# A change to a kernel

A Trainium2 kernel in raw Bass. Each change is traced through the code before it is run; then its result is given, and at the end why.

## The inputs

The reference program's inputs, by name, type and shape:

~~~text
L0_attn_x: float32 [8, 1024, 512]
L0_attn_W_in: float32 [512, 2048]
L0_attn_conv_w: float32 [1024, 1, 4]
L0_attn_conv_b: float32 [1024]
L0_attn_W_x: float32 [1024, 33]
L0_attn_A_log: float32 [1024, 16]
L0_attn_D_param: float32 [1024]
L0_attn_dt_bias: float32 [1024]
L0_attn_W_out: float32 [1024, 512]
L0_ffn_w_gate: float32 [1408, 512]
L0_ffn_w_up: float32 [1408, 512]
L0_ffn_w_down: float32 [512, 1408]
~~~

## The kernel

This version passes the check below. Parts that the changes do not touch are left out, as marked.

~~~python
from contextlib import ExitStack
import concourse.bass as bass
from concourse import mybir
F32 = mybir.dt.float32
F32R = mybir.dt.float32r
I32 = mybir.dt.int32
ALU = mybir.AluOpType
ACT = mybir.ActivationFunctionType
# ... lines 9 to 14 stand in the diff
EPS = 1e-5
def ident_build(pool, ident, zeroed, ready):
    pool.memset(ident[:, :], 0.0).then_inc(zeroed, 1)
    pool.wait_ge(zeroed, 1)
    pool.affine_select(out=ident[:, :], in_=ident[:, :], compare_op=ALU.not_equal, fill=1.0,
                       base=0, pattern=[[-1, P]], channel_multiplier=1).then_inc(ready, 1)
class Step:
    def __init__(self, q, p):
        self.q, self.p = q, p
    @staticmethod
    def number(i):
        return Step(i // 4, i % 4)
    def plus(self, d):
        return Step(self.q + (self.p + d) // 4, (self.p + d) % 4) if (self.p + d) // 4 else Step(self.q, self.p + d)
    def exists(self, count):
        return not isinstance(self.q, int) or 0 <= 4 * self.q + self.p < count
    def named(self):
        return not isinstance(self.q, int) or self.q >= 0
    def at(self, per, off):
        return self.q * (4 * per) + (self.p * per + off)
    def of_parity(self):
        return self.q * 2 + (self.p // 2 + 1)
class Quant:
# ... lines 38 to 40 left out
    def buffers(self, n, width):
        def turn(ring):
            return ring[n.p % len(ring)]
        top, scale, recip = (turn(self.small)[:, r, 0:width // QB] for r in range(3))
        return top, scale, recip, turn(self.t)[:, 0:width], turn(self.m)[:, 0:width]
    def scales(self, dve, src, width, n):
        top, scale, recip, _, _ = self.buffers(n, width)
# ... lines 48 to 53 left out
        dve.tensor_scalar(scale, top, 1.0 / 6.0, 1e-12, ALU.mult, ALU.max).then_inc(self.scaled, 1)
        dve.wait_ge(self.scaled, n.at(4, 2))
        dve.reciprocal(recip, scale).then_inc(self.scaled, 1)
        dve.wait_ge(self.scaled, n.at(4, 3))
        dve.tensor_scalar(recip, recip, TIES_DOWN, None, ALU.mult).then_inc(self.scaled, 1)
    def normalise(self, pool, src, width, n):
        _, _, recip, t, _ = self.buffers(n, width)
        pool.wait_ge(self.scaled, n.at(4, 4))
        pool.tensor_tensor(t.rearrange("p (b k) -> p b k", k=QB), src.rearrange("p (b k) -> p b k", k=QB),
                           recip.unsqueeze(2).broadcast_to([P, width // QB, QB]), ALU.mult).then_inc(self.normed, 1)
    def scales_beside_round(self, dve, src, width, n, width_before, before):
        top, scale, recip, _, _ = self.buffers(n, width)
        _, _, _, t, m = self.buffers(before, width_before)
        dve.tensor_reduce(top, src.rearrange("p (b k) -> p b k", k=QB), AX.X, ALU.max,
                          apply_absolute_value=True).then_inc(self.scaled, 1)
        dve.wait_ge(self.normed, before.at(1, 1))
# ... lines 70 to 75 left out
        dve.tensor_scalar(scale, top, 1.0 / 6.0, 1e-12, ALU.mult, ALU.max).then_inc(self.scaled, 1)
        dve.wait_ge(self.rounded, before.at(4, 1))
        dve.tensor_scalar(m, m, 1.0, MAGIC, ALU.max, ALU.mult).then_inc(self.rounded, 1)
        dve.wait_ge(self.scaled, n.at(4, 2))
        dve.reciprocal(recip, scale).then_inc(self.scaled, 1)
        dve.wait_ge(self.rounded, before.at(4, 2))
        dve.tensor_tensor(t, t, m, ALU.add).then_inc(self.rounded, 1)
        dve.wait_ge(self.scaled, n.at(4, 3))
        dve.tensor_scalar(recip, recip, TIES_DOWN, None, ALU.mult).then_inc(self.scaled, 1)
        dve.wait_ge(self.rounded, before.at(4, 3))
        dve.tensor_tensor(t, t, m, ALU.subtract).then_inc(self.rounded, 1)
    def round(self, dve, width, n):
# ... lines 88 to 92 left out
        dve.tensor_scalar(m, m, 1.0, MAGIC, ALU.max, ALU.mult).then_inc(self.rounded, 1)
        dve.wait_ge(self.rounded, n.at(4, 2))
        dve.tensor_tensor(t, t, m, ALU.add).then_inc(self.rounded, 1)
        dve.wait_ge(self.rounded, n.at(4, 3))
        dve.tensor_tensor(t, t, m, ALU.subtract).then_inc(self.rounded, 1)
    def scale_back(self, pool, out, width, n):
        _, scale, _, t, _ = self.buffers(n, width)
        pool.wait_ge(self.rounded, n.at(4, 4))
        pool.tensor_tensor(out.rearrange("p (b k) -> p b k", k=QB), t.rearrange("p (b k) -> p b k", k=QB),
                           scale.unsqueeze(2).broadcast_to([P, width // QB, QB]), ALU.mult).then_inc(self.quantised, 1)
def phase_w(nc, ctx, w_gate, w_up, w_down, conv_w, gu, wd, ident, tap_d):
    H, I = w_gate.shape[1], w_gate.shape[0]
    NI, NH = I // P, H // P
    def sb(name, shape, dt=F32):
        return ctx.enter_context(nc.sbuf_tensor(name, shape, dt))
    def sem(name):
        return ctx.enter_context(nc.semaphore(name))
# ... lines 110 to 114 left out
    ND, KC = tap_d.shape[0], tap_d.shape[2]
    taps, diag = sb("w_taps", [P, ND, KC]), [sb(f"w_diag{p}", [P, KC, P]) for p in range(2)]
    turned = [ctx.enter_context(nc.psum_tensor(f"w_turned{p}", [P, 4, P], F32)) for p in range(4)]
    zeroed, ident_ready = sem("w_zeroed"), sem("w_ident")
    loaded = [sem(f"w_loaded{p}") for p in range(3)]
    q_sems = [sem(f"w_{n}") for n in ("scaled", "normed", "rounded", "quantised")]
    normed, quantised = q_sems[1], q_sems[3]
    w_turned, w_hi, w_lo = sem("w_turned"), sem("w_hi"), sem("w_lo")
    taps_loaded, diag_set, diag_stored = sem("taps_loaded"), sem("diag_set"), [sem(f"diag_stored{p}") for p in range(2)]
# ... lines 124 to 131 left out
    def _(sp):
        for s, (src, width, _, _) in enumerate(steps):
# ... lines 134 to 139 left out
            if s >= 8 and s - 8 < ND:
# ... lines 141 to 143 left out
        for p in range(2):
            sp.wait_ge(diag_stored[p], 16 * (ND // 2))
# ... lines 146 to 183 left out
    def _(act):
        for g in range(len(groups)):
# ... lines 186 to 188 left out
            if g < ND:
# ... lines 190 to 193 left out
                for k in range(KC):
                    nc.scalar.activation(diag[g % 2][:, k, :], ident[:, :], ACT.Copy,
                                         scale=taps[:, g, k:k + 1]).then_inc(diag_set, 1)
# ... lines 197 to 207 left out
def phase_a(nc, ctx, x, gu, wd, ident, res, xnt):
    T, H = x.shape
    I = gu[0].shape[2] // 2
# ... lines 211 to 215 left out
    NJ, NT = len(JS), len(TG)
    def sb(name, shape, dt=F32):
        return ctx.enter_context(nc.sbuf_tensor(name, shape, dt))
    def psum(name, shape):
        return ctx.enter_context(nc.psum_tensor(name, shape, F32))
    def sem(name):
        return ctx.enter_context(nc.semaphore(name))
# ... lines 223 to 234 left out
    gate = [psum(f"gate{p}", [P, 512]) for p in range(2)]
    up = [psum(f"up{p}", [P, 512]) for p in range(2)]
    turn = [psum(f"turn{p}", [P, 4, P]) for p in range(2)]
    down = [psum(f"down{p}", [P, 512]) for p in range(2)]
    half_set = sem("half_set")
    x_loaded = [sem(f"x_loaded{p}") for p in range(2)]
    ln_vec, rstd_ready = sem("ln_vec"), sem("rstd_ready")
    qx_sems, qh_sems = ([sem(f"{q}_{n}") for n in ("scaled", "normed", "rounded", "quantised")] for q in ("qx", "qh"))
    x_turned, xnt_copied, xq_hi, xq_lo = sem("x_turned"), sem("xnt_copied"), sem("xq_hi"), sem("xq_lo")
    xnt_stored = sem("xnt_stored")
    gu_done, sg_ready, h_ready = sem("gu_done"), sem("sg_ready"), sem("h_ready")
    h_turned, hq_hi, hq_lo = sem("h_turned"), sem("hq_hi"), sem("hq_lo")
    down_done, res_ready = sem("down_done"), sem("res_ready")
    res_stored, rt_loaded = ([sem(f"{s}{p}") for p in range(2)] for s in ("res_stored", "rt_loaded"))
# ... lines 249 to 293 left out
    def _(dve):
        nc.vector.memset(half[:, :], -0.5).then_inc(half_set, 1)
        def norm(t):
# ... lines 297 to 302 left out
            nc.vector.tensor_scalar(rstd[:, 0:1], mv[:, 1:2], EPS, None, ALU.add).then_inc(ln_vec, 1)
# ... lines 304 to 307 left out
            nc.vector.tensor_scalar(xn[:, :], xt[t.p % 2][:, :], mv[:, 0:1], rstd[:, 1:2],
                                    ALU.subtract, ALU.mult).then_inc(ln_vec, 1)
            dve.wait_ge(ln_vec, t.at(4, 4))
            q_x.scales(nc.vector, xn[:, :], H, t)
        def multiply(t, j):
# ... lines 313 to 317 left out
            nc.vector.tensor_tensor(h[t.p][:, a:b], up[bank][:, 0:b - a], sg[bank][:, 0:b - a],
                                    ALU.mult).then_inc(h_ready, 1)
# ... lines 320 to 330 left out
        def part(t):
            after, before, done = t.plus(1), t.plus(-1), t.plus(-3)
            has_h = t.plus(-2).exists(TILES)
            if done.exists(TILES):
                dve.wait_ge(rt_loaded[done.p % 2], done.of_parity() * 16)
                dve.wait_ge(down_done, done.at(1, 1))
                nc.vector.tensor_tensor(rt[done.p % 2][:, :], down[done.p % 2][:, :], rt[done.p % 2][:, :],
                                        ALU.add).then_inc(res_ready, 1)
            if before.exists(TILES):
                dve.wait_ge(h_ready, before.at(NJ, NJ))
                q_h.scales(nc.vector, h[before.p][:, :], I, before)
# ... lines 342 to 354 left out
            if before.exists(TILES):
                q_h.round(nc.vector, I, before)
# ... lines 357 to 362 left out
    def _(pool):
        pool.wait_ge(half_set, 1)
        def part(t):
            after, before = t.plus(1), t.plus(-1)
            if before.exists(TILES):
                q_h.normalise(nc.gpsimd, h[before.p][:, :], I, before)
# ... lines 369 to 375 left out
            if before.exists(TILES):
                q_h.scale_back(nc.gpsimd, h[before.p][:, :], I, before)
        over_tiles(pool, part, 1, 1)
    @block.scalar
    def _(act):
        def silu(t, j):
# ... lines 382 to 394 left out
        def part(t):
            after = t.plus(1)
            has_h = t.plus(-2).exists(TILES)
            if t.exists(TILES):
                silu(t, 0)
# ... lines 400 to 402 left out
            if t.exists(TILES):
                silu(t, 1)
# ... lines 405 to 412 left out
            if t.exists(TILES):
                silu(t, 2)
# ... lines 415 to 420 left out
    def _(pe):
# ... lines 422 to 443 left out
        def turn_h(t, g):
            two = t.plus(-2)
            if g == 0:
                pe.wait_ge(q_h.quantised, two.at(1, 1))
            if g == 2:
                pe.wait_ge(hq_lo, two.at(NT, 1))
            elif t.exists(TILES):
                pe.wait_ge((xnt_copied, xq_lo)[g], t.at(1, 1))
            else:
                pe.wait_ge(hq_lo, two.at(NT, g - 1))
            turn_blocks(turn[turn_bank(t, g)], h[two.p], *TG[g]).then_inc(h_turned, 1)
        def turn_x(t, k):
            after, two = t.plus(1), t.plus(-2)
            pe.wait_ge(*((ln_vec, after.at(4, 4)), (q_x.quantised, after.at(1, 1)))[k])
            if two.exists(TILES):
                pe.wait_ge(hq_lo, two.at(NT, 2 + k))
# ... lines 460 to 462 left out
        def part(t):
            after, two = t.plus(1), t.plus(-2)
            if t.exists(TILES):
                gate_up(t, 0)
            if two.exists(TILES):
# ... lines 468 to 471 left out
            if two.exists(TILES):
# ... lines 473 to 479 left out
            if two.exists(TILES):
                if two.plus(-2).exists(TILES):
                    pe.wait_ge(res_ready, two.plus(-2).at(1, 1))
                pe.wait_ge(hq_lo, two.at(NT, NT))
                split_product(down[two.p % 2][:, :], [
                    ([hqt[s][:, k, :] for s in range(2)], [wd[s][:, k, :] for s in range(2)])
                    for k in range(NI)]).then_inc(down_done, 1)
        over_tiles(pe, part, 1, 2)
class Chunk:
    def __init__(self, q, r):
        self.q, self.r = q, r
    @property
    def c(self):
        return self.q * 2 + self.r
    @property
    def second(self):
        return self.r % 2 == 1
    def plus(self, d):
        return Chunk(self.q, self.r + d)
    def exists(self, count):
# ... lines 500 to 506 stand in the diff
    DI, NS = A_log.shape
    D = W_out.shape[1]
    ND, GD, NT, KC = DI // P, 4, CL // P, conv_w.shape[2]
# ... lines 510 to 516 stand in the diff
    def psum(name, shape):
        return ctx.enter_context(nc.psum_tensor(name, shape, F32))
    def sem(name):
        return ctx.enter_context(nc.semaphore(name))
    w_in, w_out = sb("w_in", [P, KH, 2 * DI]), sb("w_out", [P, ND, D])
    w_x_raw = sb("w_x_raw", [P, ND, NR])
    w_x = sb("w_x", [P, ND, NR])
    tap_bias, dtb, dpar = sb("tap_bias", [P, ND]), sb("dtb", [P, ND]), sb("dpar", [P, ND])
    a_neg = sb("a_neg", [P, ND, NS])
    tap_diag = [sb(f"tap_diag{p}", [P, KC, P]) for p in range(2)]
    xb = [sb(f"xb{p}", [P, KC - 1 + CL]) for p in range(2)]
    xs = [sb(f"xs{p}", [P, CL]) for p in range(2)]
    x_in, x_z = sb("x_in", [P, KH, CL]), sb("x_z", [P, KH, CL])
    xc = sb("xc", [P, ND, CL])
    halo = sb("halo", [P, ND, KC - 1])
    dt = [sb(f"dt{g}", [P, GD, CL]) for g in range(2)]
    u = [sb(f"u{g}", [P, GD, CL]) for g in range(2)]
    acc = [sb(f"acc{g}", [P, NT, GW]) for g in range(2)]
    v = [sb(f"v{p}", [P, GD, CL]) for p in range(2)]
    h = [sb(f"hs{p}", [P, GD, CL]) for p in range(2)]
    b_rep = [sb(f"b_rep{p}", [P, CL]) for p in range(4)]
    dt_rep = sb("dt_rep", [P, CL])
    ssm_sb = sb("ssm_sb", [NR, CL])
    c_now, c_next = sb("c_now", [P, NT, NS]), sb("c_next", [P, NT, NS])
    carry = sb("carry", [P, NS, ND])
# ... lines 542 to 548 stand in the diff
        sem(s) for s in ("small_loaded", "w_in_x_loaded", "w_in_z_loaded", "w_out_loaded"))
    a_exp, w_set = sem("a_exp"), sem("w_set")
    x_in_loaded, x_z_loaded = sem("x_in_loaded"), sem("x_z_loaded")
    ip_done, ip_copied, cv_done, cv_copied = sem("ip_done"), sem("ip_copied"), sem("cv_done"), sem("cv_copied")
    halo_kept, xc_ready, tap_loaded = sem("halo_kept"), sem("xc_ready"), [sem(f"tap_loaded{p}") for p in range(2)]
    ssm_done, ssm_copied, ssm_stored, dt_rep_loaded = (sem(s) for s in ("ssm_done", "ssm_copied", "ssm_stored", "dt_rep_loaded"))
    ct_done, ct_copied, c_set = sem("ct_done"), sem("ct_copied"), sem("c_set")
    sp_ops, relu_set, dt_ready, u_ready = sem("sp_ops"), sem("relu_set"), sem("dt_ready"), sem("u_ready")
    xs_ready, xd_done, acc_set = sem("xs_ready"), sem("xd_done"), sem("acc_set")
    z_done, z_copied, z_ready, y2_ready = sem("z_done"), sem("z_copied"), sem("z_ready"), sem("y2_ready")
# ... lines 559 to 564 stand in the diff
          (17, "wo", 1, 0), (21, "ip", 3), (24, "cv", 2), (27, "wo", 1, 1), (30, "yt", 1, 2), (31, "cv", 3),
          (34, "xd", 1, 0), (35, "ip", 4), (38, "yt", 1, 3), (39, "wo", 1, 2), (42, "xd", 1, 1), (43, "ip", 5),
          (47, "wo", 1, 3), (50, "xd", 1, 2), (51, "xd", 1, 3), (52, "cv", 4), (54, "ip", 6), (58, "cv", 5),
          (60, "ip", 7), (64, "cv", 6), (66, "z", 0, 0), (70, "cv", 7), (72, "z", 0, 1), (76, "z", 0, 2),
          (79, "z", 0, 3), (83, "ssm"), (89, "yt", 0, 0), (90, "yt", 0, 1), (91, "wo", 0, 0), (95, "ct"),
          (95, "wo", 0, 1), (99, "yt", 0, 2), (100, "xd", 0, 0), (101, "wo", 0, 2), (104, "yt", 0, 3),
          (105, "xd", 0, 1), (106, "wo", 0, 3), (109, "xd", 0, 2), (111, "z", 1, 0), (114, "z", 1, 1),
          (118, "xd", 0, 3), (119, "z", 1, 2), (122, "z", 1, 3)]
    UNITS = {"ip": KH, "cv": KC, "z": KH, "wo": GD, "ssm": ND, "xd": 1, "yt": 1, "ct": 1}
    units_at = [[] for _ in range(4 * SLOTS)]
    place, room = 0, 1
    for i, part_ in enumerate(MM):
        for unit in range(UNITS[part_[1]]):
            while room == 0 or place < part_[0]:
                place += 1
                room = (4 * (place + 1)) // 3 - (4 * place) // 3
# ... lines 581 to 608 stand in the diff
               31: [("sp", 0, 2), ("sp", 0, 3), ("du", 0, 2), ("du", 0, 3)]}
    SP_AT = {2: [("load", 1, 0), ("load", 1, 1)], 5: [("tap", 2)], 7: [("tap", 3)], 8: [("store", 1, 0)],
             9: [("store", 1, 1), ("load", 1, 2)], 10: [("tap", 4), ("load", 1, 3)], 11: [("tap", 5)], 13: [("store", 1, 2)],
             15: [("store", 1, 3)], 16: [("tap", 6)], 17: [("tap", 7), ("x_in",)], 19: [("tap", 0)],
             20: [("load", 0, 0), ("load", 0, 1)], 21: [("tap", 1)], 23: [("ssm",)], 25: [("store", 0, 0)],
             26: [("store", 0, 1), ("load", 0, 2)], 27: [("load", 0, 3)], 28: [("store", 0, 2)], 29: [("store", 0, 3)],
             31: [("x_z",)]}
    def bank_of(*task):
        return next(n for n, m in enumerate(MM) if m[1:] == task) % 2
# ... lines 618 to 624 stand in the diff
        return c
    def wait(eng, sem_, value):
        if not isinstance(value, int) or value > 0:
            eng.wait_ge(sem_, value)
    def over_chunks(eng, part):
        for r in (-1, 0, 1):
            part(Chunk(0, r))
        with eng.Fori(1, NC // 2 - 1) as q:
            part(Chunk(q, 0))
            part(Chunk(q, 1))
        for r in (0, 1, 2):
            part(Chunk(NC // 2 - 1, r))
    def copied_out(c, task):
        what, args = task[1], task[2:]
        o = whose(c, what, args[0] if args else None)
        if what == "ip":
            return o, ip_copied, o.at(ND, args[0] + 1)
        if what == "cv":
            return o, cv_copied, o.at(ND, args[0] + 1)
        if what in ("ssm", "ct"):
            return o, (ssm_copied if what == "ssm" else ct_copied), o.at(1, 1)
        return o, {"yt": yt_copied, "wo": added, "xd": acc_set, "z": z_copied}[what], o.at(8, 4 * args[0] + args[1] + 1)
    def token_rows(dram, c, t):
        start = c.at(CL, t * P)
# ... lines 649 to 651 left out
    def _(sp):
        w_in_rows = W_in.rearrange("(k p) n -> p k n", p=P)
        for dest, src in ((tap_bias[:, :], conv_b.rearrange("(k p) -> p k", p=P)),
                          (dtb[:, :], dt_bias.rearrange("(k p) -> p k", p=P)),
                          (dpar[:, :], D_param.rearrange("(k p) -> p k", p=P)),
                          (a_neg[:, :, :], A_log.rearrange("(k p) n -> p k n", p=P)),
                          (w_x_raw[:, :, :], W_x.rearrange("(k p) n -> p k n", p=P))):
            sp.dma_start(dest, src, allow_slow_non_contiguous=True).then_inc(small_loaded, 16)
        sp.dma_start(w_in[:, :, 0:DI], w_in_rows[:, :, 0:DI]).then_inc(w_in_x_loaded, 16)
        def chunk_of(dram, c):
            return dram[c.c] if isinstance(c.q, int) else dram[bass.ds(c.c, 1)].rearrange("o p k t -> (o p) k t")
        def ssm_rows(c, a, b):
            return (ssm_d[c.c, a:b, :] if isinstance(c.q, int) else
                    ssm_d[bass.ds(c.c, 1), a:b, :].rearrange("o r t -> (o r) t"))
        def load_taps(o, i):
            wait(sp, cv_done, o.at(ND, i - 1))
            sp.dma_start(tap_diag[i % 2][:, :, :], tap_d[i]).then_inc(tap_loaded[i % 2], 16)
        sp.dma_start(x_in[:, :, :], chunk_of(xnt, Chunk(0, 0))).then_inc(x_in_loaded, 16)
        for i in range(2):
            load_taps(Chunk(0, 0), i)
# ... lines 672 to 678 stand in the diff
            sp.dma_start(b_rep[k % 4][:, :], ssm_rows(c, row, row + 1).broadcast_to([P, CL])).then_inc(b_loaded[k % 4], 16)
        def move(c, what, *args):
            o = whose(c, what, *args[:1])
            if what == "tap":
                i, = args
                o = c.plus(1 if i >= 2 else 2)
                if o.exists(NC):
                    load_taps(o, i)
            elif what == "x_in":
                o = c.plus(2)
                if o.exists(NC):
                    wait(sp, ip_done, o.at(ND, 0))
                    sp.dma_start(x_in[:, :, :], chunk_of(xnt, o)).then_inc(x_in_loaded, 16)
            elif what == "x_z":
                o = c.plus(1)
                if o.exists(NC):
                    wait(sp, z_done, o.at(8, 0))
                    sp.dma_start(x_z[:, :, :], chunk_of(xnt, o)).then_inc(x_z_loaded, 16)
            elif what == "ssm":
                if o.exists(NC):
                    wait(sp, u_ready, o.at(8, 0))
# ... lines 700 to 702 left out
                    sp.dma_start(dt_rep[:, :], ssm_rows(o, 2 * NS, NR).broadcast_to([P, CL])).then_inc(dt_rep_loaded, 16)
            elif o.exists(NC):
# ... lines 705 to 709 left out
                    wait(sp, added, o.at(8, 4 * g + t + 1))
                    sp.dma_start(token_rows(out if g else res, o, t), rt[t % 2][:, :]).then_inc(rt_stored[t % 2], 16)
        def part(c):
            for k in range(SLOTS):
                for what in SP_AT.get(k, ()):
                    move(c, *what)
                if k + 3 < SLOTS:
                    if c.exists(NC):
                        load_b(c, k + 3)
                elif c.plus(1).exists(NC):
                    load_b(c.plus(1), k + 3 - SLOTS)
        over_chunks(sp, part)
        for p in range(2):
# ... lines 723 to 737 stand in the diff
                return
            if what == "y2":
                wait(pool, z_ready, o.at(4, 2 * g + j // 2 + 1))
                wait(pool, summed, o.at(128, 64 * g + 61 + j))
                nc.gpsimd.tensor_tensor(sz[:, j, :], acc[g][:, j, :], sz[:, j, :], ALU.mult).then_inc(y2_ready, 1)
            elif what == "sp":
                wait(pool, sp_ops, o.at(16, 8 * g + 7 + j // 2))
                wait(pool, relu_set, o.at(8, 4 * g + j + 1))
                nc.gpsimd.tensor_tensor(dt[g][:, j, :], dt[g][:, j, :], u[g][:, j, :], ALU.add).then_inc(dt_ready, 1)
            else:
                wait(pool, xc_ready, o.at(ND, GD * g + j + 1))
                wait(pool, dt_ready, o.at(8, 4 * g + j + 1))
                nc.gpsimd.tensor_tensor(u[g][:, j, :], dt[g][:, j, :], xc[:, GD * g + j, :], ALU.mult).then_inc(u_ready, 1)
        def part(c):
            for k in range(SLOTS):
                if c.exists(NC):
                    drive(c, k)
                for what in POOL_AT.get(k, ()):
                    extra(c, *what)
        over_chunks(pool, part)
# ... lines 758 to 763 stand in the diff
            if not o.exists(NC):
                return
            if what == "ip":
                i = args[0]
                x, made = xb[i % 2], mm[bank_of("ip", i)]
# ... lines 769 to 775 stand in the diff
                nc.scalar.activation(x[:, KC - 1:], made[:, :], ACT.Copy).then_inc(ip_copied, 1)
                return
            if what == "cv":
                i = args[0]
                if i % GD == 0:
                    g = i // GD
                    wait(act, u_ready, o.at(8, 4 * g - 4))
                    wait(act, xs_ready, o.at(8, 4 * g - 4))
                    wait(act, ssm_done, o.at(1, 0))
                wait(act, cv_done, o.at(ND, i + 1))
                nc.scalar.activation(xc[:, i, :], mm[bank_of("cv", i)][:, :], ACT.Copy).then_inc(cv_copied, 1)
                return
            if what == "silu_xc":
                i = args[0]
                wait(act, cv_copied, o.at(ND, i + 1))
                nc.scalar.activation(xc[:, i, :], xc[:, i, :], ACT.Silu, bias=tap_bias[:, i:i + 1]).then_inc(xc_ready, 1)
                return
            if what in ("ssm", "ct"):
                if what == "ssm":
                    wait(act, ssm_stored, o.at(16, 0))
                    wait(act, ssm_done, o.at(1, 1))
                    nc.scalar.activation(ssm_sb[:, :], mm[bank_of("ssm")][0:NR, :], ACT.Copy).then_inc(ssm_copied, 1)
                else:
                    wait(act, c_set, o.at(1, 0))
                    wait(act, ct_done, o.at(1, 1))
                    nc.scalar.activation(c_next[:, :, :], mm[bank_of("ct")][:, 0:NT * NS].rearrange("p (t s) -> p t s", t=NT),
# ... lines 802 to 807 stand in the diff
                nc.scalar.activation(two, two, ACT.Silu).then_inc(z_ready, 1)
                return
            t = args[1]
            if what == "z":
                wait(act, yt_done, o.at(8, 4 * g))
                wait(act, z_done, o.at(8, 4 * g + t + 1))
                nc.scalar.activation(sz[:, t, :], mm[bank_of("z", g, t)][:, :], ACT.Copy).then_inc(z_copied, 1)
            elif what == "xs":
                i = GD * g + t
                wait(act, xc_ready, o.at(ND, i + 1))
                wait(act, xd_done, o.at(ND, i - 1))
                nc.scalar.activation(xs[t % 2][:, :], xc[:, i, :], ACT.Copy, scale=dpar[:, i:i + 1]).then_inc(xs_ready, 1)
            elif what == "xd":
                wait(act, y2_ready, o.at(8, 4 * g - 4))
                wait(act, xd_done, o.at(8, 4 * g + t + 1))
                nc.scalar.activation(acc[g][:, :, t * P:(t + 1) * P],
                                     mm[bank_of("xd", g, t)][:, :].rearrange("p (t d) -> p t d", t=NT),
                                     ACT.Copy).then_inc(acc_set, 1)
            elif what == "yt":
                wait(act, wo_done, o.at(8, 4 * g + t - 1))
                wait(act, yt_done, o.at(8, 4 * g + t + 1))
                nc.scalar.activation(yt[t % 2][:, :, :], mm[bank_of("yt", g, t)][:, :].rearrange("p (j d) -> p j d", j=GD),
                                     ACT.Copy).then_inc(yt_copied, 1)
            elif what == "abs":
                wait(act, decay_ready, o.at(128, 64 * g - 64))
                wait(act, dt_rep_loaded, o.at(16, 16))
                nc.scalar.activation(dt[g][:, t, :], dt_rep[:, :], ACT.Abs,
# ... lines 835 to 841 stand in the diff
            else:
                two = dt[g][:, 2 * t:2 * t + 2, :]
                if what == "exp":
                    wait(act, sp_ops, o.at(16, 8 * g + 2 * t + 2))
                    nc.scalar.activation(two, two, ACT.Exp, scale=-1.0).then_inc(sp_ops, 1)
                else:
                    wait(act, sp_ops, o.at(16, 8 * g + 5 + t))
# ... lines 849 to 865 stand in the diff
                    if kept.exists(NC) and not kept.second:
# ... lines 867 to 872 stand in the diff
        dve.wait_ge(small_loaded, 80)
        dve.wait_ge(a_exp, 1)
        nc.vector.tensor_scalar(a_neg[:, :, :], a_neg[:, :, :], -1.0, None, ALU.mult).then_inc(w_set, 1)
# ... lines 876 to 881 stand in the diff
                wait(dve, rt_loaded[t % 2], o.at(64, 32 * g + 16 * (t // 2) + 16))
# ... lines 883 to 901 stand in the diff
            if s == 0:
                wait(dve, acc_set, c.at(8, 4 * g + 4))
                if g == 0 and t == 0:
                    wait(dve, c_set, c.at(1, 1))
            else:
                wait(dve, summed, c.at(128, n - 3))
            wait(dve, turned, c.at(128, n + 1))
            nc.vector.scalar_tensor_tensor(out=acc[g][:, t, :], in0=ht[n % 2][:, :, :].rearrange("p j d -> p (j d)"),
                                           scalar=c_now[:, t, s:s + 1], in1=acc[g][:, t, :],
# ... lines 911 to 922 stand in the diff
                for what in DVE_AT.get(n, ()):
                    extra(c, *what)
        over_chunks(dve, part)
    @block.tensor
    def _(pe):
        pe.wait_ge(w_in_x_loaded, 16)
        def products(c, n, unit):
            task = MM[n]
            what, args = task[1], task[2:]
            o = whose(c, what, *(args[:1] if what not in ("ip", "cv") else ()))
            if not o.exists(NC):
                return
            if unit == 0:
                for back in range(n - 2, -len(MM) - 1, -2):
                    owner, sem_, value = copied_out(c if back >= 0 else c.plus(-1), MM[back % len(MM)])
                    if owner.exists(NC):
                        wait(pe, sem_, value)
                        break
            bank, first, last = mm[n % 2], unit == 0, unit == UNITS[what] - 1
            if what == "ip":
                i, k = args[0], unit
                if first:
                    wait(pe, x_in_loaded, o.at(16, 16))
                made, done = nc.tensor.matmul(bank[:, :], w_in[:, k, i * P:(i + 1) * P], x_in[:, k, :],
                                              start=first, stop=last), ip_done
            elif what == "cv":
                i, k = args[0], unit
                if first:
                    wait(pe, tap_loaded[i % 2], o.at(64, 16 * (i // 2) + 16))
                    wait(pe, ip_copied, o.at(ND, i + 1))
                tap = KC - 1 - k
                skip = 0 if o.second else k
                made, done = nc.tensor.matmul(bank[:, skip:], tap_diag[i % 2][:, tap, :], xb[i % 2][:, tap + skip:tap + CL],
                                              start=first, stop=last), cv_done
            elif what == "z":
                (g, t), k = args, unit
                if first:
# ... lines 960 to 962 left out
                made, done = nc.tensor.matmul(bank[:, :], x_z[:, k, t * P:(t + 1) * P],
                                              w_in[:, k, DI + g * GW:DI + (g + 1) * GW],
                                              start=first, stop=last), z_done
            elif what == "ssm":
                if first and isinstance(c.q, int) and c.c == -1:
                    pe.wait_ge(w_set, 4)
                wait(pe, xc_ready, o.at(ND, unit + 1))
                made, done = nc.tensor.matmul(bank[0:NR, :], w_x[:, unit, :], xc[:, unit, :],
                                              start=first, stop=last), ssm_done
            elif what == "ct":
                wait(pe, ssm_copied, o.at(1, 1))
                for t in range(NT):
                    made, done = nc.tensor.matmul(bank[:, t * NS:(t + 1) * NS], ssm_sb[0:NS, t * P:(t + 1) * P],
                                                  ident[0:NS, 0:NS], start=True, stop=True), ct_done
            elif what == "xd":
                g, j = args
                wait(pe, xs_ready, o.at(ND, GD * g + j + 1))
                for t in range(NT):
                    made, done = nc.tensor.transpose(bank[:, t * P:(t + 1) * P], xs[j % 2][:, t * P:(t + 1) * P],
                                                     ident[:, :]), xd_done
            elif what == "yt":
                g, t = args
                wait(pe, y2_ready, o.at(8, 4 * g + t + 1))
                for j in range(GD):
                    made, done = nc.tensor.transpose(bank[:, j * P:(j + 1) * P], sz[:, t, j * P:(j + 1) * P],
                                                     ident[:, :]), yt_done
            else:
                (g, t), j = args, unit
                if first:
                    if isinstance(c.q, int) and c.c == 0 and (g, t) == (0, 0):
                        pe.wait_ge(w_out_loaded, 16)
                    wait(pe, yt_copied, o.at(8, 4 * g + t + 1))
                made, done = nc.tensor.matmul(bank[:, :], yt[t % 2][:, j, :], w_out[:, GD * g + j, :],
                                              start=first, stop=last), wo_done
            if last:
# ... lines 998 to 1004 stand in the diff
            last.then_inc(turned, 1)
        def part(c):
            for n in range(4 * SLOTS):
                before, m = (c, n - 4) if n >= 4 else (c.plus(-1), n + 4 * SLOTS - 4)
                if before.exists(NC):
                    turn_states(before, m)
                for i, unit in units_at[n]:
                    products(c, i, unit)
        over_chunks(pe, part)
def program(nc, x, W_in, conv_w, conv_b, W_x, A_log, D_param, dt_bias, W_out, w_gate, w_up, w_down, out):
    T, H = x.shape
    I = w_gate.shape[0]
    CL = 512
    res = nc.dram_tensor("res_d", [T, H], F32, kind="Internal").ap()
    xnt = nc.dram_tensor("xnt_d", [T // CL, P, H // P, CL], F32, kind="Internal").ap()
    ssm = nc.dram_tensor("ssm_d", [T // CL, 2 * A_log.shape[1] + 1, CL], F32, kind="Internal").ap()
    tap = nc.dram_tensor("tap_d", [conv_w.shape[0] // P, P, conv_w.shape[2], P], F32, kind="Internal").ap()
    with ExitStack() as whole:
# ... lines 1023 to 1030 left out
        with ExitStack() as ctx:
            phase_b(nc, ctx, xnt, res, ssm, tap, ident, out, W_in, conv_w, conv_b, W_x, A_log, D_param, dt_bias, W_out)
# ... lines 1033 to 1050 left out
~~~

## The check

Each version is built for the chip and then run in the instruction-level simulator with its race detector on. The run must end, and the outputs must be finite and agree with the reference within bounds. A version can fail by a data race, a semaphore race, a deadlock, NaN or inf, wrong values, a read of memory that it has not written, or a refusal by the build. The simulator fills memory that was never written with NaN and refuses most reads of bytes that still belong to an earlier tile.

## Change 1, to the kernel above

~~~diff
--- before.py
+++ after.py
@@ -9,6 +9,7 @@
 AX = mybir.AxisListType
 P = 128
 QB = 16
+EXP_LN = "natural_log_exp_and_others"
 EXPONENT = 0x7F800000
 MAGIC = 1.5 * 2.0 ** 22
 TIES_DOWN = 1.0 - 2.0 ** -23
@@ -500,7 +501,7 @@
         return not isinstance(self.q, int) or 0 <= self.c < count
     def at(self, per, off):
         return self.q * (2 * per) + (self.r * per + off)
-    def in_firsts(self, per, off):
+    def in_halves(self, per, off):
         return self.q * per + (self.r // 2 * per + off)
 def phase_b(nc, ctx, xnt, res, ssm_d, tap_d, ident, out, W_in, conv_w, conv_b, W_x, A_log, D_param, dt_bias, W_out):
     NC, KH, CL = xnt.shape[0], xnt.shape[2], xnt.shape[3]
@@ -510,7 +511,6 @@
     NR = 2 * NS + 1
     GW = GD * P
     SLOTS = 2 * NS
-    LAG = 5
     assert ND == 2 * GD and NT == 4 and D == CL and GW == 512 and KC == 4
     def sb(name, shape, dt=F32):
         return ctx.enter_context(nc.sbuf_tensor(name, shape, dt))
@@ -542,7 +542,8 @@
     sz = sb("sz", [P, NT, GW])
     yt = [sb(f"yt{p}", [P, GD, P]) for p in range(2)]
     rt = [sb(f"rtb{p}", [P, D]) for p in range(2)]
-    decay = [psum(f"decay{p}", [P, CL]) for p in range(4)]
+    a_first, carried_in = sb("a_first", [P, 2, NS]), sb("carried_in", [P, 2, NS])
+    decay = [psum(f"decay{p}", [P, 2, CL]) for p in range(2)]
     ht = [psum(f"ht{p}", [P, GD, P]) for p in range(2)]
     mm = [psum(f"mm{p}", [P, 512]) for p in range(2)]
     small_loaded, w_in_x_loaded, w_in_z_loaded, w_out_loaded = (
@@ -559,6 +560,8 @@
     yt_done, yt_copied, wo_done, added = sem("yt_done"), sem("yt_copied"), sem("wo_done"), sem("added")
     rt_loaded, rt_stored = ([sem(f"{s}{p}") for p in range(2)] for s in ("rtb_loaded", "rtb_stored"))
     b_loaded = [sem(f"b_loaded{p}") for p in range(4)]
+    gap_set, a_first_ready, carried_in_ready, v_made = (
+        sem(s) for s in ("gap_set", "a_first_ready", "carried_in_ready", "v_made"))
     v_ready, decay_ready, scanned, turned, summed, carried = (
         sem(s) for s in ("v_ready", "decay_ready", "scanned", "turned", "summed", "carried"))
     MM = [(0, "ip", 0), (4, "ip", 1), (7, "cv", 0), (10, "yt", 1, 0), (11, "ip", 2), (14, "cv", 1), (17, "yt", 1, 1),
@@ -581,28 +584,28 @@
             units_at[place].append((i, unit))
             room -= 1
     assert len(MM) % 2 == 0 and room >= 0
-    ACT_AT = {4: [("silu_z", 1, 0), ("silu_z", 1, 1)],
+    ACT_AT = {4: [("silu_z", 1, 0)],
               6: [("ip", 0), ("abs", 1, 0)], 7: [("abs", 1, 1)], 8: [("abs", 1, 2)], 9: [("ip", 1), ("abs", 1, 3)],
-              10: [("exp", 1, 0)], 12: [("cv", 0), ("relu", 1, 0)],
+              10: [("exp", 1, 0), ("silu_z", 1, 1)], 12: [("cv", 0), ("relu", 1, 0)],
               13: [("yt", 1, 0), ("relu", 1, 1), ("exp", 1, 1)], 16: [("ip", 2), ("relu", 1, 2), ("relu", 1, 3)],
               19: [("cv", 1)], 20: [("yt", 1, 1)], 21: [("ln", 1, 0), ("ln", 1, 1)], 26: [("ip", 3)], 28: [("xs", 1, 0)],
-              29: [("cv", 2)], 30: [("xs", 1, 1)], 33: [("yt", 1, 2)], 36: [("cv", 3)], 37: [("xd", 1, 0)],
-              38: [("silu_xc", 0), ("silu_xc", 1), ("silu_xc", 2), ("silu_xc", 3)], 39: [("xs", 1, 2)],
-              40: [("ip", 4)], 41: [("yt", 1, 3)], 42: [("xs", 1, 3)], 45: [("xd", 1, 1)],
+              24: [("silu_xc", 0), ("silu_xc", 1)], 29: [("cv", 2)], 30: [("xs", 1, 1)], 33: [("yt", 1, 2)], 36: [("cv", 3)], 37: [("xd", 1, 0)],
+              38: [("silu_xc", 2), ("silu_xc", 3)], 39: [("xs", 1, 2)],
+              40: [("ip", 4), ("a_first", 1)], 41: [("yt", 1, 3)], 42: [("xs", 1, 3)], 45: [("xd", 1, 1)],
               48: [("ip", 5)], 53: [("xd", 1, 2)], 54: [("xd", 1, 3)], 57: [("cv", 4)], 60: [("ip", 6)],
-              63: [("cv", 5)], 66: [("ip", 7)], 69: [("cv", 6)], 72: [("z", 0, 0)], 75: [("cv", 7)],
-              76: [("silu_xc", 4), ("silu_xc", 5), ("silu_xc", 6), ("silu_xc", 7)], 78: [("z", 0, 1)],
-              81: [("z", 0, 2)], 87: [("z", 0, 3), ("silu_z", 0, 0), ("silu_z", 0, 1)], 92: [("ssm",), ("yt", 0, 0)],
+              63: [("cv", 5)], 66: [("ip", 7)], 68: [("silu_xc", 4), ("silu_xc", 5)], 69: [("cv", 6)], 72: [("z", 0, 0)], 75: [("cv", 7)],
+              77: [("silu_xc", 6), ("silu_xc", 7)], 78: [("z", 0, 1)],
+              81: [("z", 0, 2)], 82: [("silu_z", 0, 0)], 87: [("z", 0, 3), ("silu_z", 0, 1)], 92: [("ssm",), ("yt", 0, 0)],
               93: [("yt", 0, 1)], 96: [("xs", 0, 0)], 97: [("abs", 0, 0)],
               98: [("ct",), ("xs", 0, 1), ("abs", 0, 1)], 99: [("abs", 0, 2)], 100: [("abs", 0, 3)],
               102: [("yt", 0, 2), ("exp", 0, 0)], 103: [("xd", 0, 0), ("exp", 0, 1)], 105: [("xs", 0, 2)],
               107: [("yt", 0, 3), ("relu", 0, 0)], 108: [("xd", 0, 1)], 109: [("ln", 0, 0), ("ln", 0, 1)],
               110: [("xs", 0, 3)], 111: [("relu", 0, 1)], 112: [("xd", 0, 2)], 113: [("relu", 0, 2)],
               114: [("relu", 0, 3)], 116: [("z", 1, 0)], 120: [("z", 1, 1)], 121: [("xd", 0, 3)], 124: [("z", 1, 2)],
-              127: [("z", 1, 3)]}
+              126: [("a_first", 0)], 127: [("z", 1, 3)]}
     DVE_AT = {21: [("add", 1, 0)], 29: [("add", 1, 1)], 42: [("add", 1, 2)], 50: [("add", 1, 3)],
               94: [("add", 0, 0)], 99: [("add", 0, 1)], 104: [("add", 0, 2)], 109: [("add", 0, 3)]}
-    POOL_AT = {1: [("y2", 1, 0), ("y2", 1, 1)], 2: [("y2", 1, 2), ("y2", 1, 3)],
+    POOL_AT = {2: [("y2", 1, 0), ("y2", 1, 1)], 4: [("y2", 1, 2), ("y2", 1, 3)],
                6: [("sp", 1, 0), ("sp", 1, 1), ("du", 1, 0), ("du", 1, 1)], 8: [("sp", 1, 2), ("du", 1, 2)],
                9: [("sp", 1, 3), ("du", 1, 3)], 22: [("y2", 0, 0), ("y2", 0, 1)], 23: [("y2", 0, 2), ("y2", 0, 3)],
                29: [("sp", 0, 0), ("du", 0, 0)], 30: [("sp", 0, 1), ("du", 0, 1)],
@@ -618,7 +621,7 @@
     def whose(c, what, g=None):
         if what in ("ip", "cv", "ssm", "ct", "silu_xc"):
             return c.plus(1)
-        if what in ("abs", "exp", "ln", "relu", "sp", "du", "xs", "xd"):
+        if what in ("abs", "exp", "ln", "relu", "sp", "du", "xs", "xd", "a_first"):
             return c if g == 1 else c.plus(1)
         if what in ("wo", "yt", "y2", "silu_z", "add", "load", "store"):
             return c.plus(-1) if g == 1 else c
@@ -672,7 +675,7 @@
         sp.dma_start(w_in[:, :, DI:2 * DI], w_in_rows[:, :, DI:2 * DI]).then_inc(w_in_z_loaded, 16)
         sp.dma_start(w_out[:, :, :], W_out.rearrange("(k p) n -> p k n", p=P)).then_inc(w_out_loaded, 16)
         def load_b(c, k):
-            wait(sp, v_ready, c.at(128, 4 * (k - 4) + 4))
+            wait(sp, v_ready, c.at(64, 2 * (k - 4) + 2))
             if k % 4 == 0 or k < 3:
                 wait(sp, ssm_stored, c.at(16, 16))
             row = NS + k % NS
@@ -723,15 +726,35 @@
             sp.wait_ge(rt_stored[p], 64 * NC)
     @block.gpsimd
     def _(pool):
+        def enter(c, g):
+            wait(pool, v_ready, c.at(64, 32 * g))
+            wait(pool, a_first_ready, c.in_halves(4, 2 * g + 2))
+            if g == 0:
+                wait(pool, carried, c.in_halves(2 * NS, NS))
+            else:
+                wait(pool, carried, c.in_halves(2 * NS, 2 * NS))
+            odd = carry[:, :, GD * g:GD * g + GD].rearrange("p s (q two) -> p two q s", two=2)[:, 1]
+            nc.gpsimd.tensor_tensor(carried_in[:, :, :], a_first[:, :, :], odd, ALU.mult).then_inc(carried_in_ready, 1)
         def drive(c, k):
-            g = k // NS
-            for j in range(GD):
-                if j == 0:
+            g, s = k // NS, k % NS
+            if c.second and s == 0:
+                enter(c, g)
+            for q in range(2):
+                if q == 0:
                     wait(pool, b_loaded[k % 4], c.at(128, 16 * (k // 4) + 16))
-                if k % NS == 0:
-                    wait(pool, u_ready, c.at(8, 4 * g + j + 1))
-                wait(pool, scanned, c.at(128, 4 * (k - 2) + j + 1))
-                nc.gpsimd.tensor_tensor(v[k % 2][:, j, :], u[g][:, j, :], b_rep[k % 4][:, :], ALU.mult).then_inc(v_ready, 1)
+                if s == 0:
+                    wait(pool, u_ready, c.at(8, 4 * g + 2 * q + 2))
+                wait(pool, scanned, c.at(64, 2 * (k - 2) + q + 1))
+                two = v[k % 2][:, 2 * q:2 * q + 2, :]
+                made = nc.gpsimd.tensor_tensor(two, u[g][:, 2 * q:2 * q + 2, :],
+                                               b_rep[k % 4][:, :].unsqueeze(1).broadcast_to([P, 2, CL]), ALU.mult)
+                if c.second:
+                    made.then_inc(v_made, 1)
+                    wait(pool, carried_in_ready, c.in_halves(2, g + 1))
+                    wait(pool, v_made, c.in_halves(64, 2 * k + q + 1))
+                    first = v[k % 2][:, 2 * q + 1, 0:1]
+                    made = nc.gpsimd.tensor_tensor(first, first, carried_in[:, q, s:s + 1], ALU.add)
+                made.then_inc(v_ready, 1)
         def extra(c, what, g, j):
             o = whose(c, what, g)
             if not o.exists(NC):
@@ -758,6 +781,7 @@
     @block.scalar
     def _(act):
         act.wait_ge(small_loaded, 80)
+        nc.scalar.preload_act_table_set(EXP_LN)
         nc.scalar.activation(a_neg[:, :, :], a_neg[:, :, :], ACT.Exp).then_inc(a_exp, 1)
         def extra(c, what, *args):
             o = whose(c, what, *(args[:1] if what not in ("ip", "cv", "silu_xc") else ()))
@@ -769,7 +793,7 @@
                 wait(act, cv_done, o.at(ND, i - 1))
                 wait(act, ip_done, o.at(ND, i + 1))
                 if o.second:
-                    wait(act, halo_kept, o.in_firsts(ND, i + 1))
+                    wait(act, halo_kept, o.in_halves(ND, i + 1))
                     nc.scalar.activation(x[:, 0:KC - 1], halo[:, i, :], ACT.Copy)
                 else:
                     nc.scalar.activation(halo[:, i, :], made[:, CL - KC + 1:CL], ACT.Copy).then_inc(halo_kept, 1)
@@ -802,6 +826,15 @@
                                          ACT.Copy).then_inc(ct_copied, 1)
                 return
             g = args[0]
+            if what == "a_first":
+                if o.second:
+                    wait(act, dt_ready, o.at(8, 4 * g + 4))
+                    wait(act, carried_in_ready, o.in_halves(2, g))
+                    for q in range(2):
+                        j = 2 * q + 1
+                        nc.scalar.activation(a_first[:, q, :], a_neg[:, GD * g + j, :], ACT.Exp,
+                                             scale=dt[g][:, j, 0:1]).then_inc(a_first_ready, 1)
+                return
             if what == "silu_z":
                 two = sz[:, 2 * args[1]:2 * args[1] + 2, :]
                 wait(act, z_copied, o.at(8, 4 * g + 2 * args[1] + 2))
@@ -835,7 +868,7 @@
                                      bias=dtb[:, GD * g + t:GD * g + t + 1]).then_inc(sp_ops, 1)
             elif what == "relu":
                 if t == 0:
-                    wait(act, v_ready, o.at(128, 64 * g - 64))
+                    wait(act, v_ready, o.at(64, 32 * g - 32))
                     wait(act, dt_rep_loaded, o.at(16, 16))
                 nc.scalar.activation(u[g][:, t, :], dt_rep[:, :], ACT.Relu,
                                      bias=dtb[:, GD * g + t:GD * g + t + 1]).then_inc(relu_set, 1)
@@ -849,17 +882,19 @@
                     nc.scalar.activation(two, two, ACT.Ln, bias=1.0).then_inc(sp_ops, 1)
         def keep_states(c, k):
             g, s = k // NS, k % NS
-            wait(act, scanned, c.at(128, 4 * k + 4))
+            wait(act, scanned, c.at(64, 2 * k + 2))
             nc.scalar.activation(carry[:, s, GD * g:GD * g + GD], h[k % 2][:, :, CL - 1], ACT.Copy).then_inc(carried, 1)
         act.wait_ge(w_set, 1)
+        act.wait_ge(gap_set, 2)
         def part(c):
             for n in range(4 * SLOTS):
                 if c.exists(NC):
                     g, s, j = n // 64, n // 4 % NS, n % 4
                     if s == 0:
                         wait(act, dt_ready, c.at(8, 4 * g + j + 1))
-                    wait(act, scanned, c.at(128, n - 3))
-                    nc.scalar.activation(decay[n % 4][:, :], dt[g][:, j, :], ACT.Exp,
+                    pair, skip = n // 2, n % 2
+                    wait(act, scanned, c.at(64, pair - 1))
+                    nc.scalar.activation(decay[pair % 2][:, skip, skip:], dt[g][:, j, skip:], ACT.Exp,
                                          scale=a_neg[:, GD * g + j, s:s + 1]).then_inc(decay_ready, 1)
                 if n % 4 == 3:
                     kept, k = (c, n // 4 - 1) if n >= 4 else (c.plus(-1), SLOTS - 1)
@@ -867,6 +902,8 @@
                         keep_states(kept, k)
                 for what in ACT_AT.get(n, ()):
                     extra(c, *what)
+                if any(what[0].startswith("silu") for what in ACT_AT.get(n, ())):
+                    nc.scalar.preload_act_table_set(EXP_LN)
         over_chunks(act, part)
     @block.vector
     def _(dve):
@@ -876,6 +913,9 @@
         for a, b in ((0, NS), (NS, 0), (2 * NS, 2 * NS)):
             n = NS if a < 2 * NS else 1
             nc.vector.tensor_copy(w_x[:, :, a:a + n], w_x_raw[:, :, b:b + n]).then_inc(w_set, 1)
+        for two in decay:
+            nc.vector.memset(two[:, 1, 0:1], 0.0).then_inc(gap_set, 1)
+        dve.wait_ge(gap_set, 2)
         def extra(c, what, g, t):
             o = whose(c, what, g)
             if o.exists(NC):
@@ -883,19 +923,22 @@
                 wait(dve, wo_done, o.at(8, 4 * g + t + 1))
                 nc.vector.tensor_tensor(rt[t % 2][:, :], mm[bank_of("wo", g, t)][:, :], rt[t % 2][:, :],
                                         ALU.add).then_inc(added, 1)
-        def scan(c, n):
-            g, s, j = n // 64, n // 4 % NS, n % 4
-            k = n // 4
-            if j == 0:
+        def scan(c, pair):
+            k, q = pair // 2, pair % 2
+            g, s = k // NS, k % NS
+            if q == 0:
                 wait(dve, turned, c.at(128, 4 * (k - 2) + 4))
                 if c.second and k < 2:
-                    wait(dve, carried, c.in_firsts(32, 2 * NS - 1 + k))
+                    wait(dve, carried, c.in_halves(32, 2 * NS - 1 + k))
                 elif not c.second and k >= 2:
-                    wait(dve, carried, c.in_firsts(32, k - 1))
-            wait(dve, v_ready, c.at(128, n + 1))
-            wait(dve, decay_ready, c.at(128, n + 1))
-            nc.vector.tensor_tensor_scan(h[k % 2][:, j, :], decay[n % 4][:, :], v[k % 2][:, j, :],
-                                         carry[:, s, GD * g + j:GD * g + j + 1] if c.second else 0.0,
+                    wait(dve, carried, c.in_halves(32, k - 1))
+            wait(dve, v_ready, c.at(64, pair + 1))
+            wait(dve, decay_ready, c.at(128, 2 * pair + 2))
+            first = GD * g + 2 * q
+            nc.vector.tensor_tensor_scan(h[k % 2][:, 2 * q:2 * q + 2, :].rearrange("p j t -> p (j t)"),
+                                         decay[pair % 2][:, :, :].rearrange("p j t -> p (j t)"),
+                                         v[k % 2][:, 2 * q:2 * q + 2, :].rearrange("p j t -> p (j t)"),
+                                         carry[:, s, first:first + 1] if c.second else 0.0,
                                          ALU.mult, ALU.add).then_inc(scanned, 1)
         def add_state(c, n):
             g, s, t = n // 64, n // 4 % NS, n % 4
@@ -911,12 +954,12 @@
                                            op0=ALU.mult, op1=ALU.add).then_inc(summed, 1)
         def part(c):
             for n in range(4 * SLOTS):
-                before, m = (c, n - LAG) if n >= LAG else (c.plus(-1), n + 4 * SLOTS - LAG)
-                if c.exists(NC):
-                    scan(c, n)
+                before, m = (c, n - 4) if n >= 4 else (c.plus(-1), n + 4 * SLOTS - 4)
+                if c.exists(NC) and n % 2 == 0:
+                    scan(c, n // 2)
                 if before.exists(NC):
                     add_state(before, m)
-                if n == LAG - 1 and c.exists(NC):
+                if n == 3 and c.exists(NC):
                     wait(dve, summed, c.at(128, 0))
                     wait(dve, ct_copied, c.at(1, 1))
                     nc.vector.tensor_copy(c_now[:, :, :], c_next[:, :, :]).then_inc(c_set, 1)
@@ -998,7 +1041,7 @@
                 made.then_inc(done, 1)
         def turn_states(c, n):
             k, t = n // 4, n % 4
-            wait(pe, scanned, c.at(128, 4 * k + 4))
+            wait(pe, scanned, c.at(64, 2 * k + 2))
             wait(pe, summed, c.at(128, n - 1))
             for j in range(GD):
                 last = nc.tensor.transpose(ht[n % 2][:, j, :], h[k % 2][:, j, t * P:(t + 1) * P], ident[:, :])
~~~

### Trace

1. Hunks in order.
- `EXP_LN` is added and `in_firsts` is renamed `in_halves`. `LAG` goes.
- SBUF gains `a_first` and `carried_in`, both [P,2,NS]. PSUM `decay` becomes two [P,2,CL] tensors. Semaphores `gap_set`, `a_first_ready`, `carried_in_ready` and `v_made` are new.
- ACT_AT moves `silu_z` and `silu_xc` and adds `a_first`. POOL_AT moves `y2`. `whose` learns `a_first`.
- `load_b` counts `v_ready` at 64 per chunk. Pool gains `enter`, and `drive` works in pairs with a fix of one column.
- ACT gains table preloads, the `a_first` branch, new `relu` and `keep_states` counts, the `gap_set` wait and the `skip` write.
- DVE memsets the gap, scans pairs and lags by 4. PE's `turn_states` uses the new `scanned` count.

2. Space. PSUM: `decay` takes 2 x 2 banks, `ht` 2 and `mm` 2, which is 8 of 8, as before. SBUF, taking NS=16, ND=8 and KH=4 (D=CL=512; KH is inferred): the large tensors (`w_in` 32 KiB, `w_out` 16, `tap_diag`/`xb`/`xs` 12, `x_in`/`x_z` 16, `xc`/`dt`/`u`/`acc`/`v`/`h` 96, `b_rep` 8, `dt_rep`/`ssm_sb` 4, `sz` 8, `yt`/`rt` 8) come to 204800 bytes. `w_x` and its raw copy 2112, `a_neg` 512, `carry` 512, `c_now`/`c_next` 512, `ident` 512, small ones 216 and the new pair 256 give 209432. The Trainium skill's SBUF page leaves about 208 KiB, 212992 bytes. It fits.

3. Who writes `decay[p][:, 1, 0]`? ACT writes `decay[pair % 2][:, skip, skip:]`. For n=0 that is row 0 from column 0; for n=1 it is row 1 from column 1. Column 0 of row 1 comes only from `memset(two[:, 1, 0:1], 0.0)`, and `gap_set` reaches 2 before ACT enters `part` and before DVE scans. No later write touches it. At that column the scan gives 0*state + v, so the second block starts clean.

4. PSUM reuse. For n=4, pair 2, ACT waits for `scanned` 1, so pair 0 has finished with `decay[0]`. For n=127, pair 63, it waits for 62, covering pair 61. At n=0 of the next chunk it waits for 64c-1, covering pair 62. DVE waits for `decay_ready` at 2*pair+2. ACT therefore never writes a bank that DVE is reading. The scan reads two adjacent banks, which the skill's advanced-details page allows on trn2.

5. Counts per chunk: `v_ready` and `scanned` are each 32*2=64, and `decay_ready` is 128. `load_b` at k=4 waits for 2, both halves of slot 0. `relu` g=1 waits for all 64 of the previous chunk, and g=0 for its first 32. `keep_states` k waits for 2k+2. `turn_states` waits for the same. Pool at k=2, q=0 waits for 1, pair 0, before it rewrites `v[0]` columns 0-1. All match.

6. Does the second chunk carry state into odd j? `a_first` row q is exp(`a_neg`[4g+2q+1] * `dt`[g][2q+1, 0]), and `odd` picks `carry` index 2q+1 within the group, shaped [P,2,NS]. Their product is added to v at `2*q+1`, column 0. That equals decay*initial + v. Even j uses `carry[:, s, first:first+1]` as the initial. The value is right, and a first chunk has initial 0 on both.

7. Ordering of the fix. The large Pool multiply increments `v_made`, and Pool waits at 64 per second chunk, 2k+q+1, before the add. The GPSIMD page warns that Pool order alone is not a barrier between cores; this wait and `carried_in_ready` supply one. Only the add increments `v_ready` there, so DVE sees the corrected column.

8. Can `carried_in` or `a_first` be overwritten early? `enter` waits for `v_ready` at 64c+32g, so every previous add has read `carried_in`. ACT's `a_first` waits for `carried_in_ready` at 2q+g: g=1 waits for this chunk's first `enter`, g=0 for the last one of the previous pair. `a_first_ready` is four per second chunk and `enter` waits for 2g+2. `carried` is 32 per first chunk; waits of 16 and 32 cover group 0 and group 1.

9. Later writes over the new reads. `carry` is rewritten by `keep_states` only after the next first chunk's scan, which needs a later `v_ready`, behind `enter`. `dt[g]` is rewritten by `abs` after `decay_ready` of the group's decays, queued behind `a_first` on ACT's strict FIFO. Both are ordered by completion.

10. Deadlock at `a_first` 0, ACT n=126? It needs `dt_ready` 4 of the next chunk, Pool slot 31. Pool's `drive` there needs `scanned` 60, so decays up to n=119, plus `ln` at 109 and `relu` at 114, all earlier on ACT. DVE's pair 59 at n=118 needs adds up to m=113 or so; PE's next products need copies ACT issues by 121. No cycle. `a_first` 1 at n=40 needs Pool slot 9, which needs `scanned` 16, decays up to 31; `ln` is at 21.

11. Moved work. `y2` 1,2 in Pool slot 4 needs `silu_z` 1,1 at ACT n=10; that decay needs `scanned` 4, so only v slots 0 and 1, already issued. PE needs `yt` 1,2 at place 30. `silu_z` 0,0 at 82 follows `z` 0,1 at 78. `silu_xc` pairs at 24, 38, 68 and 77 follow copies at 12/19, 29/36, 57/63 and 69/75. No ACT_AT key occurs twice.

12. DVE with lag 4. At n=4k the scan waits for `turned` 4(k-2)+4; PE turns that block at n=4k-1, whose `summed` wait is met by adds m up to 4k-7. At n=3, `add_state` 127 of the previous chunk comes before the `c_now` copy, and the first read at n=4 waits for `c_set`. In the second chunk k=0 waits for `carried` 31 and k=1 for 32, kept at ACT n=127 and n=3. Each is reachable.

13. Borders. For `a_first`, Chunk(0,-1) exists only through plus(1), which is not second, so no `a_first` runs. r=1 gives r//2=0, and Fori starts at q=1 with two `carried_in_ready`, as 2q says. Chunk r=2 plus 1 does not exist.

14. Operands: `scale=dt[...][:, j, 0:1]` is a legal [P,1] pointer; Pool operands are all SBUF; the fp32 PSUM writes are aligned. The preload names the set holding exp and ln, and the work between is Copy, Abs and Relu, which the skill calls filler in every set. How the builder treats the preload is not shown.

15. Forecast: no fault was met. The riskiest access is the one-column add into `v`, closed by `wait(pool, v_made, ...)` ahead of it and `made.then_inc(v_ready, 1)` after it. The remaining doubt is in the unprinted lines and the preload call. A pass is expected.

Verdict before the run: it passes the check (chance of passing: 84 in 100).

### Result

The version passed the check. It also gave the right result on a Trainium2 chip.

## Why change 1 passed

A near version failed with a data race:

~~~text
PsumBankConflict: PSUM bank conflict (core 0): Activation WRITE(decay0) and the earlier DVE WRITE(decay0) both use PSUM bank 1, partitions 0-31, and nothing orders them: the earlier instruction is DVE instruction #2104 and engine Activation is only synchronized with DVE instructions through #2103.
Prior Instruction I-11969 : DVE Memset out=[dt.float32@decay0_set+512:[[1024, 128], [1, 1]]] mode=Const constant=0  update:S[gap_set]++1
[cut]
~~~

From that version to this one:

~~~diff
--- before.py
+++ after.py
@@ -728,4 +728,5 @@
     def _(pool):
         def enter(c, g):
+            wait(pool, v_ready, c.at(64, 32 * g))
             wait(pool, a_first_ready, c.in_halves(4, 2 * g + 2))
             if g == 0:
@@ -885,4 +886,5 @@
             nc.scalar.activation(carry[:, s, GD * g:GD * g + GD], h[k % 2][:, :, CL - 1], ACT.Copy).then_inc(carried, 1)
         act.wait_ge(w_set, 1)
+        act.wait_ge(gap_set, 2)
         def part(c):
             for n in range(4 * SLOTS):
~~~

The easiest place to break was the start-up write of `decay[0]`. DVE's `memset(two[:, 1, 0:1], 0.0)` fills column 0 of row 1, and ACT's write for n=1 starts at column 1 of that row. No byte is shared, but the bank is. The Trainium skill's PSUM page has two engines on one bank and 32-partition quadrant collide even at disjoint columns, and the checker applied that rule. `act.wait_ge(gap_set, 2)`, before `part` on ACT, orders both memsets ahead of every decay write.

The near version lacks that line. Its message names the DVE Memset with `update:S[gap_set]++1` at `decay0_set+512`, bank 1, against an Activation write of `decay0`. ACT was synchronized only through DVE #2103, one before memset #2104. `act.wait_ge(w_set, 1)` covers only the negation of `a_neg`, and the memsets follow the `w_x` copies. The other ACT waits gave no order past #2103, by the message. The Activation instruction is cut from the message, so n=1 is the likely partner.

The near version also lacks `wait(pool, v_ready, c.at(64, 32 * g))` in `enter`. The printed message does not concern it; a version missing only that line is not run. The harm of the near version on a chip is not run either.

The trace in hindsight. Step 3 decided it: it has `gap_set` at 2 before ACT enters `part`, which is the order that the near version lost. It asked who fills the column and did not state that the two writers share a bank; step 4 took up bank sharing only between ACT and the scan. Recounts agree: 209432 bytes, `scanned` 60 for Pool slot 31, `carried` 31 and 32. Step 2 rested on inferred sizes and step 14 left the builder's handling of the preload open; the pass settles that it builds and runs.

To carry over. When a one-time DVE memset fills a gap in a PSUM bank that ACT later writes, check that ACT is ordered after the memset, as `act.wait_ge(gap_set, 2)` orders it here, since disjoint columns of one bank and quadrant still collide.
